# A change to a kernel

A Trainium2 kernel in raw Bass. Each change is traced through the code before it is run; then its result is given, and at the end why.

## The inputs

From the reference program:

~~~python
kernel_name = 'mk_vit_tower_cls_d1_tok_img512_r4_3752cc'
~~~

The reference program's inputs, by name, type and shape:

~~~text
x: float32 [64, 2, 104, 104]
cls_tok: float32 [1, 1, 128]
L0_tok_gamma: float32 [10, 104, 104]
L0_tok_beta: float32 [10, 104, 104]
L0_tok_W: float32 [128, 10, 8, 8]
L0_tok_b: float32 [128]
L0_attn_Wq: float32 [64, 128]
L0_attn_Wk: float32 [64, 128]
L0_attn_Wv: float32 [128, 128]
L0_attn_Wgk1: float32 [16, 128]
L0_attn_Wgk2: float32 [64, 16]
L0_attn_bgk2: float32 [64]
L0_attn_gnorm_w: float32 [32]
L0_attn_Wg: float32 [128, 128]
L0_attn_Wo: float32 [128, 128]
L0_ffn_router_w: float32 [128, 8]
L0_ffn_w1: float32 [8, 128, 512]
L0_ffn_b1: float32 [8, 512]
L0_ffn_w2: float32 [8, 512, 128]
L0_ffn_b2: float32 [8, 128]
L0_ffn_gamma: float32 [8, 128]
L0_ffn_beta: float32 [8, 128]
~~~

## The kernel

This version passes the check below. Parts that the changes do not touch are left out, as marked.

~~~python
from contextlib import ExitStack
import numpy as np
import concourse.bass as bass
from concourse import mybir
DT = mybir.dt
ALU = mybir.AluOpType
ACT = mybir.ActivationFunctionType
AX_X = mybir.AxisListType.X
F32, F16, BF16, I32, U32 = DT.float32, DT.float16, DT.bfloat16, DT.int32, DT.uint32
BATCH, CH, SIDE, PATCH, HALF = 64, 2, 104, 8, 4
GRID = SIDE // PATCH
HGRID = GRID + 1
ROWLEN = PATCH * SIDE
NSHIFT = 5
E_DIM = 128
TOK = GRID * GRID + 1
CHUNK = TOK // 2
NTOK = BATCH * TOK
GROUP = 8
NGROUP = BATCH // GROUP
MROWS, HROWS = GROUP * GRID, GROUP * HGRID
GTOK = GROUP * TOK
PAIRS = BATCH // 2
GPAIRS = GROUP // 2
PT = 2 * TOK
PTILES = -(-PT // 128)
PREST = PT - 128 * (PTILES - 1)
PCOLS = 128 * PTILES
NH, HK, HV = 4, 16, 32
NK = NH * HK
ROWS = 4
NEXP, FF = 8, 512
FC = FF // 128
YBUF = 8
PART_ROWS = NTOK // 128
SUM_ROWS = 5
NSUM = PART_ROWS // SUM_ROWS
SPACER = 256
XBUF = 8
SLOT = 256
REGION = NTOK + SLOT
NTILE = (2 * NTOK + NEXP * (SLOT - 1)) // SLOT
NTILE += NTILE % 2
XW = 130
# ... lines 45 to 48 left out
N_CONCAT = float(CH * NSHIFT * SIDE * SIDE)
EPS_TOK, EPS_LN, EPS_GN, EPS_FFN = 1e-7, 1e-5, 1e-5, 1e-6
# ... lines 51 to 59 stand in the diff
        at += n
    return cols, at
def const_array():
    cols, width = const_layout()
# ... lines 64 to 68 left out
    wt = np.array([1 if m in (0, HGRID - 1) else 2 for m in range(HGRID)] * GROUP, np.float32)
    img_h = np.repeat(np.arange(GROUP), HGRID)
    img_m = np.concatenate([np.repeat(np.arange(GROUP), GRID), np.full(HROWS - MROWS, -1)])
    for k, img in enumerate((img_h, img_m)):
# ... lines 73 to 103 left out
class Chain:
    def __init__(self, eng, sem):
        self.eng, self.sem, self.base, self.n = eng, sem, 0, 0
# ... lines 107 to 112 left out
    def step(self, ins):
        self.n += 1
        ins.then_inc(self.sem, 1)
    def settle(self):
        self.eng.wait_ge(self.sem, self.base + self.n)
        apart(self.eng)
# ... lines 119 to 121 left out
def build(nc, a, out_rows):
    cols, cwidth = const_layout()
    xs_dram = nc.dram_tensor("x_slots", (NEXP * REGION + SLOT, XW), F32, kind="Internal").ap()
    h1_dram = nc.dram_tensor("h1_rows", (NTOK, E_DIM), F32, kind="Internal").ap()
    y_dram = nc.dram_tensor("y_tokens", (2 * NTOK, E_DIM), F32, kind="Internal").ap()
    with ExitStack() as ctx:
# ... lines 128 to 131 left out
        cst = sb("cst", [128, cwidth])
# ... lines 133 to 135 left out
        ident = con("ident")
        eps = con("eps")
        h = sb("h", [128, PAIRS, PTILES, E_DIM])
        wt = sb("wt", [128, NSHIFT, E_DIM])
# ... lines 140 to 142 left out
        wproj = sb("wproj", [128, 6, E_DIM])
        nbgk = sb("nbgk", [128, 1])
        gnorm = sb("gnorm", [128, 1])
        rw = sb("rw", [128, NEXP])
# ... lines 147 to 150 left out
            def take(self, *shape, dt=F32):
                n = int(np.prod(shape))
                words = n if dt in (F32, I32, U32) else (n + 1) // 2
                v = self.home[:, self.at:self.at + words]
                self.at += words
                assert self.at <= self.end, self.at
                if dt is not F32:
                    v = v.bitcast(dt)
                if len(shape) > 1:
                    names = " ".join(f"d{i}" for i in range(len(shape)))
                    v = v.rearrange(f"p ({names}) -> p {names}", **{f"d{i}": s for i, s in enumerate(shape)})
                return v
# ... lines 163 to 165 left out
        xm = [A0.take(CH * ROWLEN) for _ in range(2)]
        xh = [A0.take(CH * ROWLEN) for _ in range(2)]
        xmn = [A0.take(GRID, CH * PATCH, PATCH) for _ in range(2)]
        xhn = [A0.take(HGRID, CH * PATCH, PATCH) for _ in range(2)]
        xe = A0.take(2, CH * PATCH, PATCH)
        sqj = A0.take(CH * ROWLEN, dt=BF16)
        gam_t = A0.take(NSHIFT, GRID, GRID)
        st = sb("st", [128, 24])
        h_words = PAIRS * PTILES * E_DIM
        AP_ = Arena(h[:, :, :, :].rearrange("p a c n -> p (a c n)"), GPAIRS * PTILES * E_DIM, h_words)
        wn = AP_.take(NSHIFT, CH * PATCH * PATCH)
        wn2 = AP_.take(6, E_DIM)
# ... lines 178 to 184 stand in the diff
        A1 = Arena()
        xn = A1.take(PTILES, E_DIM)
        xn_t = A1.take(PT)
        e_gk = A1.take(PT)
        e_dk, l_dk, cum, grow = (A1.take(TOK) for _ in range(4))
# ... lines 190 to 216 left out
        pad_i = A1.take(NEXP, dt=I32)
        pad_row = A1.take(2, XW)
# ... lines 219 to 222 left out
        A2.at = PHASE1_WORDS
# ... lines 224 to 227 left out
        at = A2.at
        A3 = Arena()
        A3.at = at - NEXP * FF
# ... lines 231 to 234 left out
        A3.at = at
        hid.append(A3.take(FC, SLOT))
        assert A3.at <= ARENA_WORDS - SPACER
        A3.at = 0
# ... lines 239 to 244 left out
        y_tok = [A3.take(SUM_ROWS, 2, E_DIM) for _ in range(YBUF)]
# ... lines 246 to 248 left out
        tile_tab = sb("tile_tab", [1, XBUF * NBLOCK], I32)
        expert_tab = sb("expert_tab", [1, NBLOCK, 2 * XBUF], I32)
# ... lines 251 to 257 stand in the diff
            "ln2_stats ln2_rstd xn2_ready xn2t_ps xn2t_sb lg_ps om_ready dif_ready edif_ready rk_ps "
            "slots_ready rank_used lg_ready max_ready best_ready pos_ready gate_done row_copied sc0 sc1 sc2 sc3 "
            "base_ready og_ready nb1_ready nb2_ready w1_loaded fw_loaded w1_upper w1_split "
            "cnt_ready cnt_ps tab_f_ready tab_ps pad_first pad_ready tab_ready pad_gone pad_stored xs0 "
            "xs1 xs2 xs3 xs4 xs5 xs6 xs7 norm_ready scl_ready gate_ready bns3_ready xt_ps xhi_ready xlo_ready "
# ... lines 263 to 269 stand in the diff
        SPARE[:] = [sem("passed")]
        block = ctx.enter_context(nc.Block())
        x_sl_loaded = [S[f"xs{n}"] for n in range(XBUF)]
# ... lines 273 to 279 stand in the diff
        RANKS = LOGITS + NEXP * PTILES
        def pairs(eng, chain, base, step):
            for p in range(PAIRS + LAST_LAG):
                def at(lag, work, *args):
                    q = p - lag
                    if 0 <= q < PAIRS:
# ... lines 286 to 291 left out
        def tiles(eng, chain, base, steps, step):
            experts, loads = [], []
            def iteration(i, u, n):
                if n == 0:
                    regs = [eng.alloc_register(name=f"expert_{len(loads)}_{r}") for r in range(2 * XBUF)]
# ... lines 297 to 315 left out
            for i in range(STEADY_TILES.stop, NTILE + LAST_TILE_LAG):
                chain.start(base)
# ... lines 318 to 323 stand in the diff
            for e in range(NEXP):
                sp.dma_start(w2_sb[:, e], a["L0_ffn_w2"][e].rearrange("(c f) n -> f c n", c=FC)).then_inc(S["fw_loaded"], 16)
            for dst, name in ((b2_all, "L0_ffn_b2"), (gam_all, "L0_ffn_gamma"), (bet_all, "L0_ffn_beta")):
                src = a[name].rearrange("(o e) n -> o e n", o=1).to_broadcast([128, NEXP, E_DIM])
                sp.dma_start(dst, src).then_inc(S["fw_loaded"], 16)
            sp.wait_ge(S["pad_ready"], 2)
# ... lines 330 to 332 left out
            with sp.Fori(0, PAIRS) as p:
                sp.wait_ge(S["h1_ready"], p + 1)
                full = 128 * (PTILES - 1)
                sp.dma_start(h1_dram[bass.ds(p * PT, full), :].rearrange("(c r) n -> r c n", r=128),
# ... lines 337 to 349 stand in the diff
                sp.wait_ge(sc, 32 * PTILES * PAIRS // ROWS)
            sp.wait_ge(S["pad_gone"], 16 * NEXP)
            def load(i, n):
                need(sp, S["y_ready"], i - XBUF + 1)
                r = sp.value_load(tile_tab[0:1, bass.ds(i, 1)], min_val=0, max_val=NEXP * REGION)
                sp.dma_start(x_sl[n], xs_dram[bass.ds(r, SLOT), :].rearrange("(s p) w -> p s w", s=2))\
                  .then_inc(x_sl_loaded[n], 16)
            for n in range(XBUF):
                load(n, n)
            sp.wait_ge(S["h1_stored"], 32 * PAIRS)
# ... lines 360 to 363 left out
            for i in range(NTILE // XBUF * XBUF, NTILE):
                load(i, i % XBUF)
            for gone in y_gone:
                sp.wait_ge(gone, 32 * (NTILE // 2))
            y_part = y_dram.rearrange("(p j k) n -> p j k n", p=128, k=2)
# ... lines 369 to 404 stand in the diff
                load_group(2 * k, 0)
                load_group(2 * k + 1, 1)
# ... lines 407 to 413 stand in the diff
                pool.dma_start(nbgk[NK * i:NK * i + NK, :], a["L0_attn_bgk2"].rearrange("(n o) -> n o", o=1))\
                    .then_inc(S["small_loaded"], 16)
            for hd in range(NH):
                pool.dma_start(gnorm[HV * hd:HV * hd + HV, :], a["L0_attn_gnorm_w"].rearrange("(n o) -> n o", o=1))\
                    .then_inc(S["small_loaded"], 16)
            for t in (gx[0][:, :, :, 0:1], gx[1][:, :, :, 0:1], gx_all[0][:, :, GTOK:], gx_all[1][:, :, GTOK:]):
                pool.memset(t, 0.0).then_inc(S["cleared"], 1)
            def after(name, pair, each=1, part=1):
                if pair < PAIRS:
                    pool.wait_ge(S[name], each * pair + part)
            def scatter(p, n):
# ... lines 425 to 427 left out
                for t in range(PTILES):
                    rows = 128 if t < PTILES - 1 else PREST
                    for k in range(2):
# ... lines 431 to 442 left out
                        pool.indirect_dma_start(
                            xs_dram, bass.IndirectOffsetOnAxis(ap=slot_i[n][0:rows, t, k:k + 1], axis=0),
                            row[n][0:rows, k, t, :], None).then_inc(scattered[n], 16)
            pool.wait_ge(S["base_ready"], 1)
            pool.memset(pad_row[:, :, 0:129], 0.0).then_inc(S["pad_ready"], 1)
            pool.memset(pad_row[:, :, 129:130], float(PAD_ID)).then_inc(S["pad_ready"], 1)
# ... lines 449 to 451 left out
            pool.wait_ge(S["pad_gone"], 16 * NEXP)
# ... lines 453 to 469 left out
            pool.wait_ge(S["tab_ready"], 1)
            tiles(pool, Chain(pool, None), 0, 0, tile_iteration)
# ... lines 472 to 513 stand in the diff
                if k == 0:
                    pe.wait_ge(S["xmn_done"], g + 1)
# ... lines 516 to 523 left out
            def y_tiles(g, par, k):
                if k == 0:
                    pe.wait_ge(S["tr_free"], 8 * g + 8)
                for j in range(2 * k, 2 * k + 2):
                    pair, t = j // PTILES, j % PTILES
                    q = GPAIRS * g + pair
                    if t == 0:
                        need(pe, S["h_added"], q - len(TOKEN_BANKS) + 1)
                        if q == 1:
                            pe.wait_ge(S["bt_ready"], 1)
# ... lines 534 to 539 left out
            def stats(g):
                pe.wait_ge(S["dsum_done"], g + 1)
                pe.wait_ge(S["asum_done"], g + 1)
                need(pe, S["var_done"], g)
                x0 = cols["stat_all"][0]
                x1 = cols["stat_edge"][0]
                for k in range(2):
                    o = ps[6][0:HROWS, 2 * k:2 * k + 2]
                    pe.matmul(o, cst[0:HROWS, x0 + k * HROWS:x0 + (k + 1) * HROWS], st[0:HROWS, 0:2], start=True, stop=False)
                    ins = pe.matmul(o, cst[0:HROWS, x1 + k * HROWS:x1 + (k + 1) * HROWS], st[0:HROWS, 2:4],
                                    start=False, stop=True)
                ins.then_inc(S["stat_ps"], 1)
            def group(g, par, tr=True, y=True, stat=True):
# ... lines 553 to 579 stand in the diff
                    ins = pe.transpose(ps[0][:, 128 * t:128 * t + 128], xn[:, t, :], ident)
                ins.then_inc(S["xnt_ps"], 1)
# ... lines 582 to 587 stand in the diff
                                        xn_t[:, TOK * i:TOK * i + TOK], start=True, stop=True, tile_position=(0, NK * i))
                ins.then_inc(S["qk_ps"], 1)
            def project_g(p, par):
                pe.wait_ge(S["xnt_sb"], p + 1)
                pe.matmul(ps[0][:, 0:PT], wproj[:, 3, :], xn_t, start=True, stop=True).then_inc(S["g_ps"], 1)
# ... lines 593 to 611 left out
            def keys(p, par):
                pe.wait_ge(S["qk_ready"], 3 * p + 3)
                need(pe, S["state_ready"], p)
                pe.transpose(ps[6][0:CHUNK, 0:128], kd[par][:, chunk(0)], ident).then_inc(S["kt_ps"], 1)
# ... lines 616 to 668 left out
            def ranks(p, par):
# ... lines 670 to 673 left out
                for t in range(PTILES):
                    rows = 128 if t < PTILES - 1 else PREST
# ... lines 676 to 680 left out
            def iteration(at):
# ... lines 682 to 691 left out
                at(2, attention_out)
# ... lines 693 to 704 stand in the diff
            copies = []
            def own(e):
                copies.append(pe.alloc_register(name=f"expert_copy_{len(copies)}"))
                pe.reg_mov(copies[-1], e)
                return bass.RuntimeValue.of_register_unchecked(copies[-1], min_val=0, max_val=NEXP - 1)
# ... lines 710 to 745 left out
            tiles(pe, Chain(pe, None), 0, 0, tile_iteration)
# ... lines 747 to 759 stand in the diff
                    for s in range(NSHIFT):
                        dst = (gam_t[:, s] if k == 0 else
                               bet_t[:, s, 1:TOK].rearrange("p (i j) -> p i j", i=GRID))[:, :, j0:j1]
                        ins = dve.tensor_copy(dst, src[:, s])
                        if ready and (half, s) == (1, NSHIFT - 1):
                            ins.then_inc(S[ready], 1)
                        else:
                            ch.step(ins)
# ... lines 768 to 791 stand in the diff
                dve.wait_ge(x_loaded[par], 16 * GROUP_DMAS * (u + 1))
                need(dve, S["xen_done"], g)
                need(dve, S["asum_done"], g)
                need(dve, S["stat_ps"], g)
                x3 = xh[par][0:HROWS, :].rearrange("r (cp w) -> r cp w", w=SIDE)
                ch.link(dve.tensor_copy(xe[0:HROWS, 0, :, HALF:PATCH], x3[:, :, 0:HALF]))
                dve.tensor_copy(xe[0:HROWS, 1, :, 0:HALF], x3[:, :, SIDE - HALF:SIDE]).then_inc(S["edge_done"], 1)
                dve.wait_ge(S["edge_done"], g + 1)
                dve.tensor_reduce(st[0:HROWS, 2:3], xe[0:HROWS].rearrange("r a b c -> r (a b c)"), AX_X, ALU.add)\
                   .then_inc(S["dsum_done"], 1)
            def stats_small(g):
                dve.wait_ge(S["stat_ps"], g + 1)
                m = st[0:HROWS, 4:8].rearrange("r (k a) -> r k a", k=2)
                ch.link(dve.tensor_scalar(st[0:HROWS, 4:8], ps[6][0:HROWS, 0:4], 1.0 / N_CONCAT, None, ALU.mult))
                ch.link(dve.tensor_tensor(st[0:HROWS, 8:10], m[:, :, 0], m[:, :, 0], ALU.mult))
                dve.tensor_tensor(st[0:HROWS, 10:12], m[:, :, 1], st[0:HROWS, 8:10], ALU.subtract).then_inc(S["var_done"], 1)
            def shifts(g):
                m = st[0:HROWS, 4:8].rearrange("r (k a) -> r k a", k=2)
                dve.wait_ge(S["rstd0_done"], g + 1)
                need(dve, S["xmn_done"], g)
                need(dve, S["xhn_done"], g)
                need(dve, S["xen_done"], g)
                dve.scalar_tensor_tensor(st[0:HROWS, 16:18], m[:, :, 0], -1.0, st[0:HROWS, 14:16],
                                         ALU.mult, ALU.mult).then_inc(S["nb_done"], 1)
# ... lines 816 to 820 left out
            def scale_fill(g, par, k):
# ... lines 822 to 824 left out
                def put(s, j0, j1, src):
                    dst = gx[par][:, s, :, 1:TOK].rearrange("p b (i j) -> p b i j", i=GRID)[:, :, :, j0:j1]
# ... lines 827 to 842 left out
            def tokens_out(g, k):
                dve.wait_ge(S["y_full"], GPAIRS * g + k + 1)
                src = ps[TOKEN_BANKS[(GPAIRS * g + k) % len(TOKEN_BANKS)]][:, 0:PCOLS].rearrange("p (t n) -> p t n", t=PTILES)
                hp = h[:, bass.ds(GPAIRS * g + k, 1), :, :].rearrange("p o t n -> p (o t) n")
                dve.tensor_tensor(hp, src, bt[:, :, :], ALU.add).then_inc(S["h_added"], 1)
            def ln1_stats(g, k):
                dve.wait_ge(S["h_added"], GPAIRS * g + k + 1)
# ... lines 850 to 859 left out
            def group(g, par, base, u, tr=True, y=True, stat=True):
                ch.start(base)
                for k in range(8):
                    if k == 1 and stat:
                        stats_sums(g + 1, 1 - par, u)
                    if k == 4 and stat:
                        stats_small(g + 1)
                    if k in (3, 4, 6, 7) and y:
                        tokens_out(g - 1, (3, 4, 6, 7).index(k))
                    if k == 5 and stat:
# ... lines 870 to 875 stand in the diff
                        ln1_stats(g - 1, (5, 7).index(k))
                    if k == 6 and stat:
                        normalise_edges(g + 1, 1 - par)
                if not tr:
                    for k in range(2, GPAIRS):
# ... lines 881 to 901 stand in the diff
            dbase += group(NGROUP, 0, dbase, NGROUP // 2, tr=False, stat=False)
# ... lines 903 to 908 stand in the diff
                for t in range(PTILES):
                    ch.step(dve.bn_stats(bns2[:, t], h[:, bass.ds(p, 1), t, :].rearrange("p o n -> p (o n)")))
                ch.settle()
# ... lines 912 to 916 left out
            def ln2_shift(p, par):
                dve.wait_ge(S["ln2_rstd"], p + 1)
                dve.scalar_tensor_tensor(nb2, mv2[:, :, 0], -1.0, rstd2, ALU.mult, ALU.mult).then_inc(S["nb2_ready"], 1)
            def scan(p, par):
                dve.wait_ge(S["l_ready"], p + 1)
                need(dve, S["e_ready"], 2 * p)
                dve.tensor_tensor_scan(cum, con("reset"), l_dk, 0.0, ALU.mult, ALU.add).then_inc(S["scan_done"], 1)
            def decayed(p, par):
# ... lines 925 to 927 left out
                for n in range(2):
                    dve.scalar_tensor_tensor(qd[par][:, n, :], ps[1][:, TOK:2 * TOK], con("eo")[:, n:n + 1], decay[par],
                                             ALU.mult, ALU.mult).then_inc(S["qk_ready"], 1)
                dve.tensor_tensor(kd[par], ps[1][:, 2 * TOK:3 * TOK], grow, ALU.mult).then_inc(S["qk_ready"], 1)
            def masked(p, par, n):
# ... lines 933 to 935 left out
                src = ps[2 + i][R, 0:PT].rearrange("p (c e t) -> p c e t", c=2, e=2)
                dst = att[R, 2 * duo:2 * duo + 2, 2 * i:2 * i + 2, :].rearrange("p e c t -> p c e t")
# ... lines 938 to 982 left out
            def one_hot(p, par):
                dve.wait_ge(S["best_ready"], p + 1)
                ch.link(dve.tensor_copy(ef[:], mi[:, :, 0:2]))
                x0, x1 = cols["expert"]
# ... lines 987 to 1034 left out
            ch.link(dve.tensor_copy(base[:, :], con("region")))
            ch.link(dve.memset(om[:, PTILES:PTILES + 1], 0.0))
            ch.link(dve.memset(o_f[:, PT:PCOLS], 0.0))
            dve.tensor_copy(ids[:, :], con("tokid")).then_inc(S["base_ready"], 1)
            dve.wait_ge(S["base_ready"], 1)
            ch.link(dve.tensor_copy(earlier_tok, con("before")))
# ... lines 1041 to 1043 left out
            dve.tensor_tensor(cnt[:, :], base[:, :], con("region"), ALU.subtract).then_inc(S["cnt_ready"], 1)
            dve.wait_ge(S["cnt_ps"], 1)
            ch.link(dve.tensor_copy(cnt_all, ps[0][:, 0:NEXP]))
            ch.link(dve.tensor_tensor(pad_f[0:1, :], cnt_all[0:1, :], con("region", 1), ALU.add))
            dve.tensor_copy(pad_i[0:1, :], pad_f[0:1, :]).then_inc(S["pad_first"], 1)
# ... lines 1049 to 1054 left out
            tile_no = con("slotid")[:, 0:1]
# ... lines 1056 to 1135 left out
            for c in range(NSUM):
                dve.wait_ge(y_loaded[c % YBUF], 16 * (c // YBUF) + 16)
                rows = h1_rows[:, SUM_ROWS * E_DIM * c:SUM_ROWS * E_DIM * (c + 1)].rearrange("p (j n) -> p j n", n=E_DIM)
                for k in range(2):
                    dve.tensor_tensor(rows, rows, y_tok[c % YBUF][:, :, k, :], ALU.add).then_inc(S["sum_ready"], 1)
                    dve.wait_ge(S["sum_ready"], 2 * c + k + 1)
# ... lines 1142 to 1158 stand in the diff
                act.wait_ge(x_loaded[par], 16 * GROUP_DMAS * (u + 1))
                need(act, S["stat_ps"], g)
                act.activation(sqj[0:HROWS, :], xh[par][0:HROWS, :], ACT.Square,
                               accum_out=st[0:HROWS, 1:2]).then_inc(S["ach"], 1)
                act.wait_ge(S["ach"], base + 1)
                act.activation(sqj[0:HROWS, :], xh[par][0:HROWS, :], ACT.Identity,
                               accum_out=st[0:HROWS, 0:1]).then_inc(S["ach"], 1)
                act.wait_ge(S["ach"], base + 2)
                act.wait_ge(S["edge_done"], g + 1)
                act.activation(sqj[0:HROWS, 0:256], xe[0:HROWS].rearrange("r a b c -> r (a b c)"), ACT.Square,
                               accum_out=st[0:HROWS, 3:4]).then_inc(S["asum_done"], 1)
            def rstd(g, base):
# ... lines 1171 to 1174 left out
                act.activation(st[0:HROWS, 12:14], st[0:HROWS, 10:12], ACT.Ln, bias=eps[0:HROWS, 0:1]).then_inc(S["ach"], 1)
                act.wait_ge(S["ach"], base + 3)
                act.activation(st[0:HROWS, 14:16], st[0:HROWS, 12:14], ACT.Exp, scale=-0.5).then_inc(S["rstd0_done"], 1)
            def normalise(g, par):
                act.wait_ge(S["nb_done"], g + 1)
                need(act, S["tr_full"], 8 * g - 12)
                act.activation(xmn[par][0:MROWS], xm[par][0:MROWS, :].rearrange("r (cp j q) -> r j cp q", j=GRID, q=PATCH),
                               ACT.Identity, bias=st[0:MROWS, 17:18], scale=st[0:MROWS, 15:16]).then_inc(S["xmn_done"], 1)
                need(act, S["tr_full"], 8 * g - 8)
                mid = xh[par][0:HROWS, :].rearrange("r (cp w) -> r cp w", w=SIDE)[:, :, HALF:SIDE - HALF]
                act.activation(xhn[par][0:HROWS, 1:GRID], mid.rearrange("r cp (n q) -> r n cp q", q=PATCH), ACT.Identity, bias=st[0:HROWS, 16:17],
                               scale=st[0:HROWS, 14:15]).then_inc(S["xhn_done"], 1)
            def group(g, par, u, stat=True):
                nu = u + par
                if stat:
                    stats_squares(g + 1, 1 - par, nu, 3 * (g + 1))
                    rstd(g + 1, 3 * (g + 1))
                    normalise(g + 1, 1 - par)
# ... lines 1193 to 1198 left out
            R = slice(0, CHUNK)
# ... lines 1200 to 1297 left out
            act.wait_ge(S["ln1_stats"], PAIRS)
            ach.start(3 * NGROUP)
            ach.link(act.activation(rs1, mv1[:, :, 1], ACT.Ln, bias=eps[:, 1:2]))
# ... lines 1301 to 1306 stand in the diff
                m = n % 2
                act.wait_ge(S["xt_ps"], i + 1)
                need(act, S["h_ps"], 4 * (i - 1))
                act.activation(x_hi[m], ps[m][:, 0:SLOT], ACT.Copy).then_inc(S["xhi_ready"], 1)
# ... lines 1311 to 1330 left out
            for c in range(NSUM):
                act.wait_ge(S["sum_ready"], 2 * c + 2)
                part = slice(SUM_ROWS * E_DIM * c, SUM_ROWS * E_DIM * (c + 1))
# ... lines 1334 to 1356 left out
~~~

## The check

Each version is built for the chip and then run in the instruction-level simulator with its race detector on. The run must end, and the outputs must be finite and agree with the reference within bounds. A version can fail by a data race, a semaphore race, a deadlock, NaN or inf, wrong values, a read of memory that it has not written, or a refusal by the build. The simulator fills memory that was never written with NaN and refuses most reads of bytes that still belong to an earlier tile.

## Change 1, to the kernel above

~~~diff
--- before.py
+++ after.py
@@ -51,9 +51,9 @@
 def const_layout():
     cols, at = {}, 0
     for name, n in (
-        ("ident", 128), ("stat_all", 2 * HROWS), ("stat_edge", 2 * HROWS), ("causal", CHUNK),
+        ("ident", 128), ("stat_all", 2 * HROWS), ("stat_edge", 2 * HROWS), ("eps", 8), ("causal", CHUNK),
         ("eo", 2), ("meanv", 128), ("before", 128), ("reset", TOK),
-        ("cls_sel", PCOLS), ("expert", 8), ("region", 8), ("eps", 8), ("tokid", PTILES), ("slotid", 2),
+        ("cls_sel", PCOLS), ("expert", 8), ("region", 8), ("tokid", PTILES), ("slotid", 2),
         ("tiles_k", 43), ("one_row", 128),
     ):
         cols[name] = (at, at + n)
@@ -178,7 +178,7 @@
         wgk1 = AP_.take(E_DIM)
         wgk2t = AP_.take(E_DIM)
         bc = AP_.take(E_DIM)
-        bet_t = AP_.take(NSHIFT, PCOLS)
+        bet_t, bt_t = AP_.take(NSHIFT, TOK), AP_.take(PCOLS)
         gb = [AP_.take(CH * ROWLEN) for _ in range(2)]
         b1_n = AP_.take(128)
         gbp = [AP_.take(GRID, CH * PATCH, PATCH) for _ in range(2)]
@@ -251,7 +251,7 @@
         b1_t = sb("b1_t", [128, NEXP * FC])
         ps = [ctx.enter_context(nc.psum_tensor(f"ps{i}", [128, 512], F32)) for i in range(8)]
         names = (
-            "c_loaded cleared wn_loaded gam_loaded bet_loaded w_loaded small_loaded xl0 xl1 edge_done dsum_done asum_done "
+            "c_loaded c_rest cleared wn_loaded gam_loaded bet_loaded w_loaded small_loaded xl0 xl1 edge_done dsum_done asum_done "
             "stat_ps var_done h_out h1_stored h1_loaded ln1_stats ln1_rstd xn_ready xnt_ps xnt_sb qk_ps carry_ps g_ps v_ps "
             "l_ready scan_done e_ready g_copied g_ready v_ready qk_ready sc_ps att_ready kt_ps kt_ready "
             "st_ps state_ready o_ps sq_ready ms_ps lms_ready u_ready fac_ready o_ready ao_ps h1_ready "
@@ -263,7 +263,7 @@
             "h_ps h_ready w2_ps xb_ready t_ready rstd3_stats rstd3_ready y_ready yg0 yg1 yl0 yl1 yl2 yl3 "
             "yl4 yl5 yl6 yl7 sum_ready rstd0_done nb_done xmn_done xhn_done tr_full tr_free y_full "
             "spaced h_added dch ach xen_done wn_ps wt_ready gam_flat gam_ps gam_ready bet_flat bet_ps bet_ready "
-            "w_ps gk2_ready gk_ps w_ready bt_ps bt_ready "
+            "w_ps gk2_ready gk_ps w_ready bt_ps bt_copied bt_turned bt_ready "
         ).split()
         S = {n: sem(n) for n in names}
         x_loaded = [S["xl0"], S["xl1"]]
@@ -273,7 +273,7 @@
         scattered = [S[f"sc{n}"] for n in range(ROWS)]
         y_gone = [S["yg0"], S["yg1"]]
         TOKEN_BANKS = (4, 5, 7)
-        CLEAR_ST, CLEAR_XH0, CLEAR_XE, CLEAR_XH1, CLEAR_BET, CLEAR_ALL = 1, 2, 3, 4, 5, 9
+        CLEAR_ST, CLEAR_XH0, CLEAR_XE, CLEAR_XH1, CLEAR_BET, CLEAR_ALL = 1, 2, 3, 4, 6, 10
         y_loaded = [S[f"yl{n}"] for n in range(YBUF)]
         LAST_LAG = 5
         LOGITS = PCOLS
@@ -318,6 +318,14 @@
                 iteration(i, i // XBUF, i % XBUF)
                 base += chain.n
             return base
+        def pad_experts(eng, experts):
+            eng.wait_ge(S["pad_first"], 1)
+            regs = [eng.alloc_register(name=f"pad_first_{e}") for e in experts]
+            eng.load(regs, pad_i[0:1, experts[0]:experts[-1] + 1])
+            for r in regs:
+                first = bass.RuntimeValue.of_register_unchecked(r, min_val=0, max_val=NEXP * REGION - SLOT)
+                eng.dma_start(xs_dram[bass.ds(first, SLOT), :].rearrange("(p s) w -> p (s w)", s=2),
+                              pad_row.rearrange("p s w -> p (s w)")).then_inc(S["pad_gone"], 16)
         def expert_sync(sp):
             sp.wait_ge(S["y_full"], PAIRS)
             sp.dma_start(w1_raw, a["L0_ffn_w1"].rearrange("e d f -> d e f")).then_inc(S["w1_loaded"], 16)
@@ -337,13 +345,7 @@
                              h[:, bass.ds(p, 1), 0:PTILES - 1, :].rearrange("p o c n -> p (o c) n")).then_inc(S["h1_stored"], 16)
                 sp.dma_start(h1_dram[bass.ds(p * PT + full, PREST), :],
                              h[0:PREST, bass.ds(p, 1), PTILES - 1, :].rearrange("p o n -> p (o n)")).then_inc(S["h1_stored"], 16)
-            sp.wait_ge(S["pad_first"], 1)
-            regs = [sp.alloc_register(name=f"pad_first_{e}") for e in range(NEXP)]
-            sp.load(regs, pad_i[0:1, :])
-            for r in regs:
-                first = bass.RuntimeValue.of_register_unchecked(r, min_val=0, max_val=NEXP * REGION - SLOT)
-                sp.dma_start(xs_dram[bass.ds(first, SLOT), :].rearrange("(s p) w -> p s w", s=2), pad_row)\
-                  .then_inc(S["pad_gone"], 16)
+            pad_experts(sp, range(0, NEXP // 2))
             sp.wait_ge(S["tab_ready"], 1)
             sp.wait_ge(S["w1_split"], NEXP)
             for sc in scattered:
@@ -369,36 +371,50 @@
             for c in range(NSUM):
                 need(sp, S["sum_ready"], 2 * (c - YBUF + 1))
                 sp.dma_start(y_tok[c % YBUF], y_part[:, SUM_ROWS * c:SUM_ROWS * c + SUM_ROWS]).then_inc(y_loaded[c % YBUF], 16)
+        def half_rows(eng, g, par, b):
+            img = a["x"][bass.ds(g * GROUP + b, 1)]
+            eng.dma_start(xh[par][HGRID * b + 1:HGRID * b + GRID, :].rearrange("m (c r) -> m c r", c=CH),
+                          img[:, :, HALF:SIDE - HALF, :].rearrange("o c (m p) w -> (o m) c (p w)", p=PATCH))\
+               .then_inc(x_loaded[par], 16)
+        def edge_rows(eng, g, par):
+            edge = HALF * SIDE
+            imgs = a["x"][bass.ds(g * GROUP, GROUP)]
+            for m, r0, at in ((0, 0, edge), (HGRID - 1, SIDE - HALF, 0)):
+                eng.dma_start(
+                    xh[par][m:m + (GROUP - 1) * HGRID + 1:HGRID, :].rearrange("b (c r) -> b c r", c=CH)[:, :, at:at + edge],
+                    imgs[:, :, r0:r0 + HALF, :].rearrange("b c p w -> b c (p w)"),
+                ).then_inc(x_loaded[par], 16)
         @block.sync
         def _(sp):
-            sp.dma_start(cst[:], a["consts"]).then_inc(S["c_loaded"], 16)
-            sp.dma_start(wn[:, :, :], a["L0_tok_W"].rearrange("e (s c) p q -> e s (c p q)", c=CH)).then_inc(S["wn_loaded"], 16)
+            part = cols["causal"][0]
+            sp.dma_start(cst[:, 0:part], a["consts"][:, 0:part]).then_inc(S["c_loaded"], 16)
+            def main_rows(g, par, b):
+                img = a["x"][bass.ds(g * GROUP + b, 1)]
+                sp.dma_start(xm[par][GRID * b:GRID * b + GRID, :].rearrange("i (c r) -> i c r", c=CH),
+                             img.rearrange("o c (i p) w -> (o i) c (p w)", p=PATCH)).then_inc(x_loaded[par], 16)
+            sp.wait_ge(S["cleared"], CLEAR_XH0)
+            for b in range(GROUP):
+                main_rows(0, 0, b)
             for s in range(NSHIFT):
                 sp.dma_start(gb[0][GRID * s:GRID * s + GRID, :].rearrange("i (c r) -> i c r", c=CH),
                              a["L0_tok_gamma"][CH * s:CH * s + CH].rearrange("c (i p) w -> i c (p w)", p=PATCH))\
                   .then_inc(S["gam_loaded"], 16)
+            sp.dma_start(wn[:, :, :], a["L0_tok_W"].rearrange("e (s c) p q -> e s (c p q)", c=CH)).then_inc(S["wn_loaded"], 16)
+            for dst, src in (
+                (bc[0:1, :], a["L0_tok_b"].rearrange("(o n) -> o n", o=1)), (bc[1:2, :], a["cls_tok"][0]),
+                (wn2[0:NK, 0, :], a["L0_attn_Wq"]), (wn2[0:NK, 1, :], a["L0_attn_Wk"]), (wgk1[0:16, :], a["L0_attn_Wgk1"]),
+                (wn2[:, 3, :], a["L0_attn_Wg"]), (wn2[:, 4, :], a["L0_attn_Wv"]), (wn2[:, 5, :], a["L0_attn_Wo"]),
+                (rw[:, :], a["L0_ffn_router_w"]), (b1_n[0:NEXP * FC, :], a["L0_ffn_b1"].rearrange("e (c f) -> (e c) f", c=FC)),
+            ):
+                sp.dma_start(dst, src).then_inc(S["w_loaded"], 16)
+            sp.dma_start(cst[:, part:], a["consts"][:, part:]).then_inc(S["c_rest"], 16)
             def load_group(g, par):
                 need(sp, S["xmn_done"], g - 1)
                 need(sp, S["xhn_done"], g - 1)
                 for b in range(GROUP):
-                    img = a["x"][bass.ds(g * GROUP + b, 1)]
-                    sp.dma_start(
-                        xm[par][GRID * b:GRID * b + GRID, :].rearrange("i (c r) -> i c r", c=CH),
-                        img.rearrange("o c (i p) w -> (o i) c (p w)", p=PATCH),
-                    ).then_inc(x_loaded[par], 16)
-                    sp.dma_start(
-                        xh[par][HGRID * b + 1:HGRID * b + GRID, :].rearrange("m (c r) -> m c r", c=CH),
-                        img[:, :, HALF:SIDE - HALF, :].rearrange("o c (m p) w -> (o m) c (p w)", p=PATCH),
-                    ).then_inc(x_loaded[par], 16)
-                edge = HALF * SIDE
-                imgs = a["x"][bass.ds(g * GROUP, GROUP)]
-                for m, r0, at in ((0, 0, edge), (HGRID - 1, SIDE - HALF, 0)):
-                    sp.dma_start(
-                        xh[par][m:m + (GROUP - 1) * HGRID + 1:HGRID, :].rearrange("b (c r) -> b c r", c=CH)[:, :, at:at + edge],
-                        imgs[:, :, r0:r0 + HALF, :].rearrange("b c p w -> b c (p w)"),
-                    ).then_inc(x_loaded[par], 16)
-            sp.wait_ge(S["cleared"], CLEAR_XH0)
-            load_group(0, 0)
+                    main_rows(g, par, b)
+                    half_rows(sp, g, par, (b + GROUP // 2) % GROUP)
+                edge_rows(sp, g, par)
             sp.wait_ge(S["cleared"], CLEAR_XH1)
             load_group(1, 1)
             with sp.Fori(1, NGROUP // 2) as k:
@@ -407,7 +423,7 @@
             expert_sync(sp)
         @block.gpsimd
         def _(pool):
-            for t in (st[:, :], xh[0], xe, xh[1], bet_t):
+            for t in (st[:, :], xh[0], xe, xh[1], bet_t, bt_t):
                 pool.memset(t, 0.0).then_inc(S["cleared"], 1)
             pool.dma_start(wn2[0:NK, 2, 0:16], a["L0_attn_Wgk2"]).then_inc(S["small_loaded"], 16)
             for i in range(2):
@@ -472,42 +488,44 @@
         @block.tensor
         def _(pe):
             pe.wait_ge(S["c_loaded"], 16)
-            pe.wait_ge(S["wn_loaded"], 16)
-            for s in range(NSHIFT):
-                ins = pe.transpose(ps[s // 4][:, 128 * (s % 4):128 * (s % 4) + 128], wn[:, s, :], ident)
-            ins.then_inc(S["wn_ps"], 1)
             def patch_transposes(k, flat, done):
                 pe.wait_ge(S[flat], 1)
                 for j in range(GRID):
                     ins = pe.transpose(ps[2 + 2 * k + j // 7][:, 65 * (j % 7):65 * (j % 7) + 65],
                                        gbp[k][0:65, j].rearrange("r a b -> r (a b)"), ident[0:65, 0:65])
                 ins.then_inc(S[done], 1)
+            def token_weights():
+                pe.wait_ge(S["wn_loaded"], 16)
+                for s in range(NSHIFT):
+                    ins = pe.transpose(ps[s // 4][:, 128 * (s % 4):128 * (s % 4) + 128], wn[:, s, :], ident)
+                ins.then_inc(S["wn_ps"], 1)
             def weight_transposes():
                 pe.wait_ge(S["w_loaded"], 16 * N_WLOADS)
                 pe.wait_ge(S["small_loaded"], 16 * N_SMALL)
-                for n, (w, rows) in enumerate(((0, NK), (1, NK), (3, 128), (4, 128))):
-                    pe.transpose(ps[7][:, 128 * n:128 * n + rows], wn2[0:rows, w, :], ident[0:rows, 0:rows])
-                pe.transpose(ps[1][:, 128:256], wn2[:, 5, :], ident)
-                pe.transpose(ps[1][:, 256:256 + NEXP * FC], b1_n[0:NEXP * FC, :], ident[0:NEXP * FC, 0:NEXP * FC])
-                pe.transpose(ps[1][0:16, 320:320 + NK], wn2[0:NK, 2, 0:16], ident[0:NK, 0:NK]).then_inc(S["w_ps"], 1)
+                pe.transpose(ps[5][:, 454:454 + NEXP * FC], b1_n[0:NEXP * FC, :], ident[0:NEXP * FC, 0:NEXP * FC])
+                pe.transpose(ps[5][0:16, 390:390 + NK], wn2[0:NK, 2, 0:16], ident[0:NK, 0:NK])
+                at = 0
+                for w, rows in ((0, NK), (1, NK), (3, 128), (4, 128), (5, 128)):
+                    ins = pe.transpose(ps[7][:, at:at + rows], wn2[0:rows, w, :], ident[0:rows, 0:rows])
+                    at += rows
+                ins.then_inc(S["w_ps"], 1)
             def decay_weights():
                 pe.wait_ge(S["gk2_ready"], 1)
+                pe.matmul(ps[4][:, 256:256 + NK], wgk1[0:16, :], wgk2t[0:16, 0:NK], start=True, stop=True).then_inc(S["gk_ps"], 1)
+            def beta_products():
+                pe.wait_ge(S["c_rest"], 16)
                 pe.wait_ge(S["wt_ready"], 2)
-                pe.matmul(ps[0][:, 0:NK], wgk1[0:16, :], wgk2t[0:16, 0:NK], start=True, stop=True).then_inc(S["gk_ps"], 1)
-            def beta_tokens(t):
-                if t == 0:
-                    pe.wait_ge(S["wt_ready"], 2)
-                    pe.wait_ge(S["bet_ready"], 1)
-                o = ps[5][:, 128 * t:128 * t + 128]
+                pe.wait_ge(S["bet_ready"], 1)
+                o = ps[4][:, 0:TOK]
                 for s in range(NSHIFT):
-                    pe.matmul(o, bet_t[:, s, 128 * t:128 * t + 128], wt[:, s, :], start=s == 0, stop=False)
+                    pe.matmul(o, wt[:, s, :], bet_t[:, s, :], start=s == 0, stop=False)
                 x0, _y = cols["cls_sel"]
-                ins = pe.matmul(o, cst[0:2, x0 + 128 * t:x0 + 128 * t + 128], bc[0:2, :], start=False, stop=True)
-                if t == PTILES - 1:
-                    ins.then_inc(S["bt_ps"], 1)
-            patch_transposes(0, "gam_flat", "gam_ps")
-            patch_transposes(1, "bet_flat", "bet_ps")
-            weight_transposes()
+                pe.matmul(o, bc[0:2, :], cst[0:2, x0:x0 + TOK], start=False, stop=True).then_inc(S["bt_ps"], 1)
+            def beta_turn():
+                pe.wait_ge(S["bt_copied"], 2)
+                for t in range(PTILES):
+                    ins = pe.transpose(ps[5][:, 128 * t:128 * t + 128], bt_t[:, 128 * t:128 * t + 128], ident)
+                ins.then_inc(S["bt_turned"], 1)
             fills = [[[(xmn[par][0:MROWS, j], MROWS) for j in range(*f)] for f in MAIN_FILLS] +
                      [[(xhn[par][0:HROWS, n], HROWS) for n in range(*f)] for f in HALF_FILLS] for par in range(2)]
             def transpose_fill(g, par, k):
@@ -553,27 +571,37 @@
                 for k in range(8):
                     if tr:
                         transpose_fill(g, par, k)
+                    if (g, k) == (1, 0):
+                        beta_turn()
                     if k == 3 and stat:
                         stats(g + 1)
                     if 1 <= k <= GPAIRS * PTILES // 2 and y:
                         y_tiles(g - 1, 1 - par, k - 1)
+            patch_transposes(0, "gam_flat", "gam_ps")
             stats(0)
+            token_weights()
+            patch_transposes(1, "bet_flat", "bet_ps")
+            weight_transposes()
+            pe.wait_ge(S["wt_ready"], 2)
+            pe.wait_ge(S["gam_ready"], 1)
+            group(0, 0, y=False)
             decay_weights()
-            beta_tokens(0)
-            pe.wait_ge(S["gam_ready"], 1)
-            pe.wait_ge(S["w_ready"], 1)
-            group(0, 0, y=False)
-            for t in range(1, PTILES):
-                beta_tokens(t)
+            beta_products()
             group(1, 1)
             group(2, 0)
             for g in range(3, NGROUP - 1):
                 group(g, g % 2)
             group(NGROUP - 1, 1, stat=False)
             group(NGROUP, 0, tr=False, stat=False)
+            def keep_clock(bank):
+                pe.matmul(ps[bank][:, 0:PCOLS], ident, cst[:, 0:PCOLS], start=True, stop=True)
             def chunk(c):
                 return slice(CHUNK * c, CHUNK * c + CHUNK)
             def front_transpose(p, par):
+                if p == 1:
+                    pe.wait_ge(S["h_added"], PAIRS)
+                if 1 <= p < 4:
+                    keep_clock(7)
                 pe.wait_ge(S["xn_ready"], PTILES * p + PTILES)
                 need(pe, S["v_ready"], p)
                 for t in range(PTILES):
@@ -582,6 +610,8 @@
             def project_decays(p, par):
                 pe.wait_ge(S["xnt_sb"], p + 1)
                 need(pe, S["qk_ready"], 3 * p)
+                if 1 <= p < 7:
+                    keep_clock(1)
                 for n, w in enumerate((2, 0, 1)):
                     for i in range(2):
                         ins = pe.matmul(ps[1][NK * i:NK * i + NK, TOK * n:TOK * n + TOK], wproj[:, w, 0:NK],
@@ -693,12 +723,16 @@
                 at(1, outputs)
                 at(3, route_transpose)
                 at(0, keys)
+            for _ in range(7):
+                keep_clock(2)
             pairs(pe, Chain(pe, None), 0, iteration)
             pe.wait_ge(S["cnt_ready"], 1)
             pe.matmul(ps[0][:, 0:NEXP], con("one_row", 1), cnt[0:1, :], start=True, stop=True).then_inc(S["cnt_ps"], 1)
             pe.wait_ge(S["tab_f_ready"], 1)
             pe.transpose(ps[1][0:1, 0:128], tab_f[:, 0:1], ident)
             pe.transpose(ps[1][0:1, 128:256], tab_f[:, 1:2], ident).then_inc(S["tab_ps"], 1)
+            for _ in range(8):
+                keep_clock(0)
             pe.wait_ge(S["tab_ready"], 1)
             pe.wait_ge(S["w1_split"], NEXP)
             pe.wait_ge(S["fw_loaded"], 16 * (NEXP + 3))
@@ -747,13 +781,14 @@
         @block.vector
         def _(dve):
             ch = Chain(dve, S["dch"])
-            dve.wait_ge(S["wn_ps"], 1)
-            dve.tensor_copy(wt[:, 0:4, :], ps[0][:, :].rearrange("p (s n) -> p s n", s=4)).then_inc(S["wt_ready"], 1)
-            dve.tensor_copy(wt[:, 4, :], ps[1][:, 0:128]).then_inc(S["wt_ready"], 1)
-            for k, (loaded, flat) in enumerate((("gam_loaded", "gam_flat"), ("bet_loaded", "bet_flat"))):
+            def patches_flat(k, loaded, flat):
                 dve.wait_ge(S[loaded], 16 * NSHIFT)
                 dve.tensor_copy(gbp[k][0:65], gb[k][0:65, :].rearrange(
                     "r (cp j q) -> r j cp q", j=GRID, q=PATCH)).then_inc(S[flat], 1)
+            def token_weights_out():
+                dve.wait_ge(S["wn_ps"], 1)
+                dve.tensor_copy(wt[:, 0:4, :], ps[0][:, :].rearrange("p (s n) -> p s n", s=4)).then_inc(S["wt_ready"], 1)
+                dve.tensor_copy(wt[:, 4, :], ps[1][:, 0:128]).then_inc(S["wt_ready"], 1)
             def patches_out(k, ready):
                 for half, (j0, j1) in enumerate(((0, 7), (7, 13))):
                     src = ps[2 + 2 * k + half][:, 0:65 * (j1 - j0)].rearrange("p (j s i) -> p s i j", s=NSHIFT, i=GRID)
@@ -768,24 +803,25 @@
             def beta_out():
                 dve.wait_ge(S["cleared"], CLEAR_BET)
                 dve.wait_ge(S["bet_ps"], 1)
-                patches_out(1, None)
-                ch.settle()
-                dve.tensor_copy(bet_t[:, :, TOK:PT], bet_t[:, :, 0:TOK]).then_inc(S["bet_ready"], 1)
+                patches_out(1, "bet_ready")
             def weights_out():
                 dve.wait_ge(S["w_ps"], 1)
                 dve.wait_ge(S["small_loaded"], 16 * N_SMALL)
-                dve.tensor_copy(wgk2t[0:16, 0:NK], ps[1][0:16, 320:320 + NK]).then_inc(S["gk2_ready"], 1)
-                ch.step(dve.tensor_copy(b1_t[:, :], ps[1][:, 256:256 + NEXP * FC]))
+                ch.step(dve.tensor_copy(b1_t[:, :], ps[5][:, 454:454 + NEXP * FC]))
+                dve.tensor_copy(wgk2t[0:16, 0:NK], ps[5][0:16, 390:390 + NK]).then_inc(S["gk2_ready"], 1)
                 ch.step(dve.tensor_scalar(wproj[:, 0, 0:NK], ps[7][:, 0:NK], HK ** -0.5, None, ALU.mult))
-                ch.step(dve.tensor_copy(wproj[:, 1, 0:NK], ps[7][:, 128:128 + NK]))
-                ch.step(dve.tensor_copy(wproj[:, 3:5, :], ps[7][:, 256:512].rearrange("p (a n) -> p a n", a=2)))
-                ch.step(dve.tensor_scalar(wproj[:, 5, :], ps[1][:, 128:256], gnorm[:, 0:1], None, ALU.mult))
+                ch.step(dve.tensor_copy(wproj[:, 1, 0:NK], ps[7][:, NK:2 * NK]))
+                ch.step(dve.tensor_copy(wproj[:, 3:5, :], ps[7][:, 128:384].rearrange("p (a n) -> p a n", a=2)))
+                ch.step(dve.tensor_scalar(wproj[:, 5, :], ps[7][:, 384:512], gnorm[:, 0:1], None, ALU.mult))
                 ch.step(dve.tensor_scalar(nbgk[:, :], nbgk[:, :], -1.0, None, ALU.mult))
-            def decay_weights_out():
+            def beta_products_out():
                 dve.wait_ge(S["gk_ps"], 1)
-                dve.tensor_copy(wproj[:, 2, 0:NK], ps[0][:, 0:NK]).then_inc(S["w_ready"], 1)
+                dve.wait_ge(S["bt_ps"], 1)
+                dve.tensor_copy(wproj[:, 2, 0:NK], ps[4][:, 256:256 + NK]).then_inc(S["w_ready"], 1)
+                for i in range(2):
+                    dve.tensor_copy(bt_t[:, TOK * i:TOK * i + TOK], ps[4][:, 0:TOK]).then_inc(S["bt_copied"], 1)
             def beta_tokens_out():
-                dve.wait_ge(S["bt_ps"], 1)
+                dve.wait_ge(S["bt_turned"], 1)
                 dve.tensor_copy(bt[:, :, :], ps[5][:, 0:PCOLS].rearrange("p (a n) -> p a n", a=PTILES)).then_inc(S["bt_ready"], 1)
                 dve.wait_ge(S["bt_ready"], 1)
             def stats_sums(g, par, u):
@@ -870,6 +906,14 @@
                         shifts(g + 1)
                     if tr:
                         scale_fill(g, par, k)
+                    if (g, k) == (0, 2):
+                        beta_out()
+                    if (g, k) == (0, 4):
+                        weights_out()
+                    if (g, k) == (0, 7):
+                        beta_products_out()
+                    if (g, k) == (1, 0):
+                        beta_tokens_out()
                     if k in (0, 1) and g >= 2:
                         ln1_stats(g - 2, k + 2)
                     if k in (5, 7) and y:
@@ -881,21 +925,20 @@
                         ln1_stats(g - 1, k)
                 return ch.n
             ch.start(0)
+            dve.wait_ge(S["cleared"], CLEAR_XE)
+            stats_sums(0, 0, 0)
+            patches_flat(0, "gam_loaded", "gam_flat")
+            patches_flat(1, "bet_loaded", "bet_flat")
+            stats_small(0)
+            shifts(0)
             dve.wait_ge(S["gam_ps"], 1)
             patches_out(0, "gam_ready")
-            dve.wait_ge(S["cleared"], CLEAR_XE)
-            stats_sums(0, 0, 0)
-            beta_out()
-            weights_out()
-            stats_small(0)
-            shifts(0)
             normalise_edges(0, 0)
-            decay_weights_out()
+            token_weights_out()
             dve.wait_ge(S["gam_ready"], 1)
             dve.wait_ge(S["cleared"], CLEAR_ALL)
             dbase = ch.n
             dbase += group(0, 0, dbase, 0, y=False)
-            beta_tokens_out()
             for g in range(1, NGROUP - 1):
                 dbase += group(g, g % 2, dbase, (g + 1) // 2)
             dbase += group(NGROUP - 1, 1, dbase, NGROUP // 2, stat=False)
@@ -903,6 +946,7 @@
             dve.wait_ge(S["ln1_rstd"], 1)
             dve.scalar_tensor_tensor(nb1[:, :], mv1[:, :, 0], -1.0, rstd1[:, :], ALU.mult, ALU.mult).then_inc(S["nb1_ready"], 1)
             R = slice(0, CHUNK)
+            dve.wait_ge(S["c_rest"], 16)
             def ln2_stats(p, par):
                 dve.wait_ge(S["h1_ready"], p + 1)
                 apart(dve)
@@ -1142,17 +1186,14 @@
         @block.scalar
         def _(act):
             act.preload_act_table_set("natural_log_exp_and_others")
+            act.wait_ge(S["cleared"], CLEAR_XH0)
+            for b in range(GROUP):
+                half_rows(act, 0, 0, (b + GROUP // 2) % GROUP)
+            edge_rows(act, 0, 0)
             for s in range(NSHIFT):
                 act.dma_start(gb[1][GRID * s:GRID * s + GRID, :].rearrange("i (c r) -> i c r", c=CH),
                               a["L0_tok_beta"][CH * s:CH * s + CH].rearrange("c (i p) w -> i c (p w)", p=PATCH))\
                    .then_inc(S["bet_loaded"], 16)
-            for dst, src in (
-                (bc[0:1, :], a["L0_tok_b"].rearrange("(o n) -> o n", o=1)), (bc[1:2, :], a["cls_tok"][0]),
-                (wn2[0:NK, 0, :], a["L0_attn_Wq"]), (wn2[0:NK, 1, :], a["L0_attn_Wk"]), (wgk1[0:16, :], a["L0_attn_Wgk1"]),
-                (wn2[:, 3, :], a["L0_attn_Wg"]), (wn2[:, 4, :], a["L0_attn_Wv"]), (wn2[:, 5, :], a["L0_attn_Wo"]),
-                (rw[:, :], a["L0_ffn_router_w"]), (b1_n[0:NEXP * FC, :], a["L0_ffn_b1"].rearrange("e (c f) -> (e c) f", c=FC)),
-            ):
-                act.dma_start(dst, src).then_inc(S["w_loaded"], 16)
             act.wait_ge(S["c_loaded"], 16)
             act.wait_ge(S["cleared"], CLEAR_ST)
             def stats_squares(g, par, u, base):
@@ -1301,6 +1342,8 @@
             act.activation(rstd1[:, :], rs1, ACT.Exp, scale=-0.5).then_inc(S["ln1_rstd"], 1)
             act.wait_ge(S["nb1_ready"], 1)
             abase = pairs(act, ach, 3 * NGROUP + ach.n, iteration)
+            act.wait_ge(S["pad_ready"], 2)
+            pad_experts(act, range(NEXP // 2, NEXP))
             act.wait_ge(S["tab_ready"], 1)
             act.wait_ge(S["w1_split"], NEXP)
             def upper_half(i, n, u, e):
~~~

### Trace

1. Hunks, in order.
- `eps` moves ahead of `causal` in the const table.
- `bet_t` shrinks to 5 × TOK; `bt_t` [PCOLS] is new.
- New semaphores: `c_rest`, `bt_copied`, `bt_turned`. `CLEAR_BET` becomes 6, `CLEAR_ALL` 10.
- `pad_experts` splits the eight pad DMAs between SP and ACT, and `pad_row` is read flat.
- Group 0 loads split: SP takes `xm[0]`, ACT takes `xh[0]`; consts load in two parts; weight loads move to SP.
- The pool loop clears `bt_t` too.
- PE: new prologue order; ps[4], ps[5], ps[7] repacked; beta product and turn.
- PE: `keep_clock` on banks 0, 1, 2, 7.
- DVE: the prologue pieces move into `group(0)` and `group(1)`.
- DVE waits for `c_rest`; ACT issues loads and half the pads.

2. Constants. `HROWS` is 8 × 14 = 112, so `part` = 128 + 224 + 224 + 8 = 584, which covers `ident`, both stat matrices and `eps`. ACT reads `eps` after `act.wait_ge(S["c_loaded"], 16)`. `cls_sel` lies in the second part, and PE has `pe.wait_ge(S["c_rest"], 16)` before `beta_products`. DVE has its own `c_rest` wait before the attention phase. PE's later `con("meanv")`-style reads follow its wait. ACT const reads in left-out lines are not visible; its printed ones use `eps` only. Pool passes `base_ready`, which is later than DVE's wait.

3. Arena inside `h`. It starts at word 4·3·128 = 1536. The `bet_t` plus `bt_t` pair takes 850 + 384 = 1234 words against 1920 before, so space shrinks. Does a token write destroy them early? `wn` 640, `wn2` 768 and three 128s put `bet_t` at word 3328, in pair 8, written by `tokens_out(2, ·)` in group 3. Words of pairs 4 to 7 (`wn`, `wn2`, `wgk1`, `wgk2t`, `bc`) are written in group 2. DVE has by then waited for `wn_ps`, `w_ps`, `gk_ps`, `bt_ps` and, at (1,0), `bt_turned`; every PE read precedes one of these.

4. Clears. Pool now makes 6 + 4 increments, matching `CLEAR_BET = 6` and `CLEAR_ALL = 10`. The first four positions are unchanged. Column 0 of each `bet_t[:, s]` and columns 340 to 383 of `bt_t` hold zeros; `beta_out` waits for 6 before any write to either.

5. Group 0 loads. SP issues 8 `main_rows`; ACT issues 8 `half_rows` and 2 `edge_rows`: 18 increments of 16. The consumers wait for `16 * GROUP_DMAS`, and the old code had 8·2 + 2 = 18 as well. Can an increment of group 2 satisfy that wait early? `load_group(2, 0)` needs `xmn_done` at 1, which follows ACT's wait and, through `nb_done`, DVE's. The full count is waited for, as the Trainium skill's DMA page demands. ACT's writes to `xh[0]` follow its own `CLEAR_XH0` wait.

6. Prologue cycle test. DVE: `stats_sums(0)`, both `patches_flat`, then `stats_small(0)` waiting for `stat_ps`. PE: gamma transposes wait for `gam_flat`, already given, then `stats(0)`, then `token_weights`, beta transposes (`bet_flat` given), weight transposes. DVE then meets `gam_ps`, `wn_ps`. PE waits for `wt_ready` 2 and `gam_ready` before the fills. No cycle; `w_loaded` gets ten SP DMAs, the same list as before.

7. ps[5] sharing. Beta's second half takes 6·65 = 390 columns; the new transposes use 390 to 453 and 454 to 485. PE may write these just after `bet_ps`: can DVE's `beta_out` be reading ps[5] at that moment? `beta_out` runs after `scale_fill(0, 0, 2)`, whose data come from `group(0)` on PE, issued after `weight_transposes`. The PSUM rule about collisions is kept because PE matmuls complete in program order. The fill's `tr_full` wait stands in left-out lines, but those lines are untouched.

8. ps[4] and ps[7]. `decay_weights` waits for `gk2_ready`, from (0,4), after `beta_out` at (0,2) read ps[4] and ps[5]. The decay output is at 256 to 319, the beta product at 0 to 169. A `start=True` clears bits, not data, says the Trainium skill's PSUM page, and the decay group is finished. DVE waits for both `gk_ps` and `bt_ps` before touching the bank. ps[7] columns 64+64+128+128+128 = 512 match the reads at 0, 64, 128:384 and 384:512. PE next writes ps[7] for q = 2, after `tr_free` 8, given by DVE's fill at (0,7), behind `weights_out`.

9. Beta product and turn. `wt[:, s, :]` as stationary gives [embedding, token], with `bet_t[:, s, :]` moving and K = 128. The class row adds `bc` times `cls_sel` over 170 columns. Two copies build 340 columns, and three transposes restore [token, embedding] in the tiles `bt` expects. PE's turn waits for `bt_copied` 2. Token bank 4 for q = 0 is written at k = 1, after the turn at k = 0; bank 5 for q = 1 waits for `bt_ready`.

10. Mid-group waits. DVE at (0,7) waits for PE work after `group(0)`; its own eighth fill is already issued, so PE can finish. PE's `transpose_fill(1, ...)` needs `xmn_done` 2, from `shifts(1)` at k = 5. At (1,0) both sides fill first, then turn. No cycle. The removed PE wait on `w_ready` is covered: that DVE copy stands before the two `bt_copied` copies in a FIFO engine.

11. `keep_clock`. Its operand is columns 0 to 383, inside part one, output 384 fp32, within a bank. Bank 2 before `pairs`: PE's `y_tiles(7, ...)` waited for `tr_free` 64, so all fills were read. Bank 1: it follows `need(pe, S["qk_ready"], 3 * p)`, which implies the previous readers, the decay path of ACT included. Bank 0: `cnt_all` was read before DVE's later `tab_f_ready`, which PE waited for. Bank 7: `h_added` at 32 closes the token readers. Later users of bank 7 are not printed. The bound `p < 4`, with `route_transpose` at lag 3 issued late in an iteration, fits first use in iteration 3 after `front_transpose(3)`, but the page cannot settle it.

12. Pads. ACT waits for `pad_ready` 2 and `pad_first`; SP had `pad_ready` earlier. Four plus four DMAs give the `16 * NEXP` that SP and pool await. Both sides of the flat view hold 128 × 260 elements, and every pad row is alike, so the new slot order changes nothing. Arena reuse by `x_sl` loads follows `pad_gone`.

13. Weighing. No fault was found in the printed lines. The riskiest new access is PE's write of ps[5] beside the beta patches, closed by `beta_out` standing after `scale_fill(0, 0, 2)`. The residual risk is bank 7 under `keep_clock`. The forecast is a pass.

Verdict before the run: it passes the check (chance of passing: 82 in 100).

### Result

The version passed the check. It also gave the right result on a Trainium2 chip.

## Why change 1 passed

A near version failed with a data race:

~~~text
PsumBankConflict: PSUM bank conflict (core 0): PE WRITE(ps7) and the earlier DVE READ(ps7) both use PSUM bank 7, partitions 0-31, and nothing orders them: the earlier instruction is DVE instruction #457 and engine PE is only synchronized with DVE instructions through #456.
Prior Instruction I-10280 : DVE TensorTensor wait:S[y_full]>=30 out=[dt.float32@h_set+11136:[[12288, 128], [1, 384]]] in=[dt.float32@ps7_set:[[512, 128], [1, 384]], dt.float32@bt_set:[[384, 128], [1, 384]]] op=AluOpType.add  update:S[h_added]++1
[cut]
~~~

From that version to this one:

~~~diff
--- before.py
+++ after.py
@@ -599,5 +599,7 @@
                 return slice(CHUNK * c, CHUNK * c + CHUNK)
             def front_transpose(p, par):
-                if p < 4:
+                if p == 1:
+                    pe.wait_ge(S["h_added"], PAIRS)
+                if 1 <= p < 4:
                     keep_clock(7)
                 pe.wait_ge(S["xn_ready"], PTILES * p + PTILES)
~~~

The place most easily broken is PSUM bank 7 at the start of the attention phase. `TOKEN_BANKS = (4, 5, 7)`, so pairs with remainder 2 modulo 3 use it. The last of them is 29, and `tokens_out` reads `ps[7]` for it on DVE. `keep_clock(7)` overwrites that bank for no data reason, so no data dependence orders it after the read.

The line that keeps it right is `if 1 <= p < 4:`, since PE's `xn_ready` wait at pair 0 already comes, through ACT's `nb1_ready` wait, behind every `tokens_out`; `if p == 1:` with `pe.wait_ge(S["h_added"], PAIRS)` states that order directly. Each `tokens_out` addition increments `h_added`, so 32 means that pair 29's read has completed; PE's later trips follow that wait.

The near version used `if p < 4:` and no such wait. Its message names the DVE read, `wait:S[y_full]>=30`, output at `h_set+11136`: 11136 / 384 = 29. PE was synchronized only through DVE instruction #456, one short of #457. The writer's call is not named; it is likely `keep_clock(7)` at pair 0, ahead of the `xn_ready` wait.

The rule comes from the message and from the Trainium skill's PSUM page: accesses by two engines to one bank and quadrant must be ordered.

The trace in hindsight. Step 11 took up bank 7: "`h_added` at 32 closes the token readers", and the near run names such a reader. Step 13 ranked `ps[5]` as the riskiest new access and left bank 7 as the residual risk; no run shows a failure at `ps[5]`.

Step 3 is false in "Words of pairs 4 to 7 (`wn`, `wn2`, `wgk1`, `wgk2t`, `bc`)". Pairs 4 to 7 are words 1536 to 3071; `wgk2t` starts at 3072 and `bc` at 3200, both in pair 8, written in group 3.

Step 7 rested on an unprinted `tr_full` wait. Step 11 rested on unprinted lines for ACT's use of bank 1 and for later users of bank 7, where the lag argument was a guess. The pass settles those doubts for the checker; the correct chip run shows no harm in that run.

To carry over. When a dummy matmul is added to keep PE busy, find the last reader of its PSUM bank on another engine and check that something PE has waited for covers that read's completion before the first dummy write.
